# A change to a kernel

A Trainium2 kernel in raw Bass. Each change is traced through the code before it is run; then its result is given, and at the end why.

## The inputs

The reference program's inputs, by name, type and shape:

~~~text
x: float32 [3125, 160]
src: int32 [100000]
dst: int32 [100000]
edge_attr_3: float32 [100000, 3]
edge_attr_4: float32 [100000, 4]
edge_attr_64: float32 [100000, 64]
edge_attr_8: float32 [100000, 8]
node_vec1: float32 [3125, 1]
L0_gnn_Wsc0: float32 [64, 64]
L0_gnn_Wsc1: float32 [32, 32]
L0_gnn_Wl1_0: float32 [64, 64]
L0_gnn_Wl1_1: float32 [32, 32]
L0_gnn_Wfc1: float32 [8, 64]
L0_gnn_Wfc2: float32 [64, 64]
L0_gnn_Wfc3: float32 [64, 192]
L0_gnn_Wl2_s: float32 [96, 64]
L0_gnn_Wl2_v: float32 [96, 32]
L0_gnn_Wa: float32 [96, 1]
L1_gnn_W_skip0: float32 [64, 96]
L1_gnn_W_skip1: float32 [32, 32]
L1_gnn_W_nl0: float32 [64, 64]
L1_gnn_W_nl1: float32 [32, 32]
L1_gnn_W_fc1: float32 [64, 64]
L1_gnn_W_fc2: float32 [64, 224]
L1_gnn_W_out_s: float32 [96, 96]
L1_gnn_W_out_v: float32 [128, 32]
~~~

## The kernel

This version passes the check below. Parts that the changes do not touch are left out, as marked.

~~~python
from contextlib import ExitStack
import concourse.bass as bass
from concourse import mybir
from concourse.alu_op_type import AluOpType as ALU
F32 = mybir.dt.float32
I32 = mybir.dt.int32
ACT = mybir.ActivationFunctionType
AX = mybir.AxisListType
N, E = 3125, 100000
FT = 5
P = 128
NT = -(-N // P)
NP = NT * P
NC = NT // FT
assert NT % FT == 0
S, V = 64, 32
D = S + 3 * V
G = 4
NGRP = -(-E // (P * G))
NGRP += NGRP % 2
TILES = NGRP * G
# ... lines 22 to 35 stand in the diff
ROOT_AT = 10
CHUNK = (0, 32, 160)
WF2_PARTS = ((0, 0, 160, 32), (0, 32, 0, 64), (1, 0, 64, 96), (1, 96, 192, 32),
# ... lines 39 to 46 left out
def since(eng, sem, count):
    if not isinstance(count, int) or count > 0:
        eng.wait_ge(sem, count)
def settled(eng, sem, count, passed):
    since(eng, sem, count)
    if not isinstance(count, int):
        eng.sem_inc(passed, 1)
def steps(eng, total, body, first, unroll):
    first = min(-(-first // unroll) * unroll, total)
    last = max(first, total // unroll * unroll)
# ... lines 57 to 64 left out
def idle_matmuls(pe, bank, square, count, times=4):
    for _ in range(count):
        pe.matmul(bank, square, square.unsqueeze(1).to_broadcast([P, times, P]), start=True, stop=True)
def lagged(s, j, r, lag, unroll):
    return s - lag, j + (r - lag) // unroll, (r - lag) % unroll
def runs(u, total):
    return not isinstance(u, int) or 0 <= u < total
def gnn_kernel(nc, t, out):
    top = ExitStack()
    with top:
        def sb(ctx, name, shape, dt=F32):
            return ctx.enter_context(nc.sbuf_tensor(name, shape, dt))
        def pb(ctx, name, shape, dt=F32):
            return ctx.enter_context(nc.psum_tensor(name, shape, dt))
        def sem(ctx, name):
            return ctx.enter_context(nc.semaphore(name))
        src_f = sb(top, "src_f", [P, TILES])
        rel_f = sb(top, "rel_f", [P, TILES])
        dst_f = sb(top, "dst_f", [P, TILES])
        src_i = sb(top, "src_i", [P, TILES], I32)
        pad_off = sb(top, "pad_off", [P, TILES])
# ... lines 86 to 91 stand in the diff
        f1 = sb(top, "f1", [P, NT, D])
        xres = sb(top, "xres", [P, NT, D])
        a_col = sb(top, "a_col", [P, NT])
        a2_col = sb(top, "a2_col", [P, NT])
        win_ok = sb(top, "win_ok", [P, 1], I32)
        mv = sb(top, "mv", [P, NT, 2])
        rstd = sb(top, "rstd", [P, NT])
        ntmp = sb(top, "ntmp", [P, 2, NT])
        wf1 = sb(top, "wf1", [P, P])
        wf2 = sb(top, "wf2", [P, 3, P])
        ro_raw = sb(top, "ro_raw", [P, 3, 96])
        ro_s = sb(top, "ro_s", [P, 96])
        ro_v = sb(top, "ro_v", [P, 2, 96])
        passed = sem(top, "passed")
        passed_g = sem(top, "passed_g")
        def rows(dram, tile):
            return dram[bass.ds(tile * P, P), :]
# ... lines 109 to 123 stand in the diff
            ones = sb(c1, "ones", [P, P])
            ext = sb(c1, "ext", [P, 6])
            w_s = sb(c1, "w_s", [S, 2, S])
            w_v = sb(c1, "w_v", [96, 2, 96])
            w_s2 = sb(c1, "w_s2", [S, 2, S])
            w_v2 = sb(c1, "w_v2", [96, 2, 96])
            xt_s = sb(c1, "xt_s", [S, NP])
            xt_v = sb(c1, "xt_v", [96, NP])
            frow = sb(c1, "frow", [P, 2, FT, D])
            ps_n = [pb(c1, f"ps_n{i}", [P, 512]) for i in range(2)]
            ps_e = pb(c1, "ps_e", [P, 512])
            idx_in, tile_in, lane_ok = sem(c1, "idx_in"), sem(c1, "tile_in"), sem(c1, "lane_ok")
            dirs_in, dirs_ready, dirs_out, ones_out = (sem(c1, n) for n in ("dirs_in", "dirs_ready", "dirs_out", "ones_out"))
            dsq_done, droot_done = sem(c1, "dsq_done"), sem(c1, "droot_done")
            wn_zero, wn_in, wn_scaled = sem(c1, "wn_zero"), sem(c1, "wn_in"), sem(c1, "wn_scaled")
            x_in, a_in = sem(c1, "x_in"), sem(c1, "a_in")
            xt_in = sem(c1, "xt_in")
            f_out = [sem(c1, f"f_out{i}") for i in range(2)]
            consts = sem(c1, "consts")
            conv, ext_done, cnt_ps = sem(c1, "conv"), sem(c1, "ext_done"), sem(c1, "cnt_ps")
            n_ready, f_ready, res_ready = sem(c1, "n_ready"), sem(c1, "f_ready"), sem(c1, "res_ready")
            zeroed, dv = sem(c1, "zeroed"), sem(c1, "dv")
            block = c1.enter_context(nc.Block())
            @block.sync
            def _(sp):
                sp.dma_start(src_i[:, :], t["src_col"]).then_inc(idx_in, 16)
                sp.dma_start(dst_i[:, :], t["dst_col"]).then_inc(idx_in, 16)
                sp.dma_start(base_i[:, :], t["dst_first"][0:1, :].to_broadcast([P, NGRP])).then_inc(idx_in, 16)
                sp.dma_start(tile_i[:, :], t["tile_first"][0:1, :].to_broadcast([P, TILES])).then_inc(tile_in, 16)
                for k in range(G):
                    sp.dma_start(slot_i[32 * k:32 * k + 32, :],
                                 t["slot_first"][k:k + 1, :].to_broadcast([32, NGRP])).then_inc(tile_in, 16)
# ... lines 156 to 177 left out
            def _(pool):
                pool.memset(w_v[:, :, :], 0.0).then_inc(wn_zero, 1)
# ... lines 180 to 185 stand in the diff
                pool.wait_ge(consts, 2)
                pool.affine_select(out=ident[:, :], in_=ident[:, :], compare_op=ALU.not_equal, fill=1.0,
# ... lines 188 to 196 stand in the diff
                pe.wait_ge(xt_in, 32)
                for u in range(NT):
# ... lines 199 to 201 left out
                    parts = ps_n[r][:, 0:320].rearrange("p (k f) -> p k f", k=2)
                    here = slice(u * P, u * P + P)
                    pe.matmul(parts[:, :, 0:S], xt_s[:, here], w_s2[:, :, :], start=True, stop=True)
                    pe.matmul(parts[:, :, S:D], xt_v[:, here], w_v2[:, :, :], start=True, stop=True).then_inc(n_ready, 1)
# ... lines 206 to 209 left out
            def _(act):
# ... lines 211 to 214 left out
                act.activation(w_s2[:, :, :], w_s[:, :, :], ACT.Copy, scale=1.0 / 8.0).then_inc(wn_scaled, 1)
                act.activation(w_v2[:, :, :], w_v[:, :, :], ACT.Copy, scale=float(V) ** -0.5).then_inc(wn_scaled, 1)
                act.wait_ge(a_in, 16)
                for u in range(NT):
                    m, at = divmod(u, FT)
# ... lines 220 to 227 left out
                    act.activation(frow[:, m % 2, at, :], ps_n[u % 2][:, 0:D], ACT.Copy,
                                   scale=a_col[:, u:u + 1]).then_inc(f_ready, 1)
# ... lines 230 to 236 left out
            def _(dve):
                done = [0]
                def link(ins):
                    done[0] += 1
                    ins.then_inc(dv, 1)
                    dve.wait_ge(dv, done[0])
# ... lines 243 to 245 left out
                dve.tensor_copy(base_f[:, :], base_i[:, :]).then_inc(conv, 1)
                dve.wait_ge(conv, 3)
                link(dve.tensor_tensor(rel_f[:, :].rearrange("p (g k) -> p g k", k=G),
                                       dst_f[:, :].rearrange("p (g k) -> p g k", k=G),
                                       base_f[:, :].unsqueeze(2).to_broadcast([P, NGRP, G]), ALU.subtract))
                dve.wait_ge(a_in, 16)
                dve.tensor_tensor(a2_col[:, :], a_col[:, :], a_col[:, :], ALU.mult)
                link(dve.tensor_reduce(ext[:, 0:1], rel_f[:, :], AX.X, ALU.max))
                link(dve.tensor_reduce(ext[:, 1:2], rel_f[:, :], AX.X, ALU.min))
                link(dve.tensor_scalar(ext[:, 0:1], ext[:, 0:1], float(WIN), None, ALU.is_ge))
# ... lines 256 to 262 stand in the diff
                link(dve.tensor_reduce(ext[:, 4:5], tile_f[:, :], AX.X, ALU.min))
                link(dve.tensor_scalar(ext[:, 3:4], ext[:, 3:4], float(W8), None, ALU.is_ge))
# ... lines 265 to 274 stand in the diff
                    dve.wait_ge(dirs_in, 16 * ROW_PARTS[h][-1] + 16)
                    link(dve.tensor_tensor(sq, dirs[:, 0:n, 0, :], dirs[:, 0:n, 0, :], ALU.mult))
                    link(dve.tensor_tensor(tmp, dirs[:, 0:n, 1, :], dirs[:, 0:n, 1, :], ALU.mult))
                def row_sums(h):
                    n = len(ROW_PARTS[h])
                    sq, tmp = dirn[:, 0, 0:n, :], dirn[:, 1, 0:n, :]
                    link(dve.tensor_tensor(sq, sq, tmp, ALU.add))
                    link(dve.tensor_tensor(tmp, dirs[:, 0:n, 2, :], dirs[:, 0:n, 2, :], ALU.mult))
                    dve.tensor_tensor(sq, sq, tmp, ALU.add).then_inc(dsq_done, 1)
# ... lines 284 to 288 left out
                def row_newton(h):
                    n = len(ROW_PARTS[h])
                    inv, tmp = dirr[:, 0, 0:n, :], dirr[:, 1, 0:n, :]
# ... lines 292 to 300 left out
                for u in range(NT):
                    dve.wait_ge(f_ready, u + 1)
                    dve.scalar_tensor_tensor(xres[:, u, :], ps_n[u % 2][:, D:2 * D], a_col[:, u:u + 1], xres[:, u, :],
                                             ALU.mult, ALU.add).then_inc(res_ready, 1)
                    for h in range(2):
                        at = u - ROOT_AT - 9 * h
# ... lines 307 to 318 left out
        with ExitStack() as cs:
            r_raw = sb(cacc, "r_raw", [P, 5, 96])
            r_s = sb(cacc, "r_s", [P, 2, 65])
            r_v = sb(cacc, "r_v", [P, 4, 96])
            c2 = ExitStack()
            w1 = sb(c2, "w1", [16, P])
            w2 = sb(c2, "w2", [P, P])
            w3 = sb(c2, "w3", [P, 192])
            w3raw = ro_raw[:, 0:2, :].rearrange("p a b -> p (a b)")
            ea8 = sb(c2, "ea8", [16, 2, 256])
            y = f1[:, :, :].rearrange("p a b -> p (a b)")[:, 0:4 * TILES].rearrange("p (a c) -> p a c", c=4)
            h1 = sb(c2, "h1", [P, 2, 256])
# ... lines 331 to 346 stand in the diff
            rz, r_in, r_ok = sem(cs, "rz"), sem(cs, "r_in"), sem(cs, "r_ok")
            z_ok, tab_out, hot_out = sem(cs, "z_ok"), sem(cs, "tab_out"), sem(cs, "hot_out")
            ea8_in = [sem(cs, f"ea8_in{i}") for i in range(2)]
            gath = [sem(cs, f"gath{i}") for i in range(4)]
# ... lines 351 to 356 stand in the diff
            c3 = ExitStack()
            bst = sb(c3, "bst", [P, NT, 6])
# ... lines 359 to 361 left out
            attr_in, sq_done, root_done = sem(cs, "attr_in"), sem(cs, "sq_done"), sem(cs, "root_done")
            square_done = sem(cs, "square_done")
            wnz, wn_in2 = sem(cs, "wnz"), sem(cs, "wn_in2")
# ... lines 365 to 370 left out
            ps_r = [pb(c3, f"ps_r{i}", [P, 512]) for i in range(3)]
            ps_x = [pb(c3, f"ps_x{i}", [P, 4, P]) for i in range(2)]
            ps_y = [pb(c3, f"ps_y{i}", [P, 512]) for i in range(2)]
            ps_idle = pb(c3, "ps_idle", [P, 512])
            r_ready, al_done, xp_done, bs_done, mv_done = (sem(cs, n) for n in ("r_ready", "al_done", "xp_done", "bs_done", "mv_done"))
            ln_var, ln_root, x1_done = sem(cs, "ln_var"), sem(cs, "ln_root"), sem(cs, "x1_done")
            tr_done, xt2_done, y_ready, y_done = (sem(cs, n) for n in ("tr_done", "xt2_done", "y_ready", "y_done"))
            y_out = [sem(cs, f"y_out{i}") for i in range(2)]
# ... lines 379 to 385 stand in the diff
            c4 = ExitStack()
            ea64 = sb(c4, "ea64", [P, 2, 256])
            hid = sb(c4, "hid", [P, 2, 256])
            dst_bc = sb(c4, "dst_bc", [P, 2, P], I32)
            dir_bc = sb(c4, "dir_bc", [P, 2, P])
            src_bc = sb(c4, "src_bc", [P, 2, G, P], I32)
# ... lines 392 to 413 left out
            ea_in = [sem(cs, f"ea_in{i}") for i in range(2)]
            hot_in = [sem(cs, f"hot_in{i}") for i in range(2)]
            tabw_in = [sem(cs, f"tabw_in{i}") for i in range(2)]
            sb_in = [sem(cs, f"sb_in{i}") for i in range(2)]
            tab_in = [sem(cs, f"tab_in{i}") for i in range(NTAB)]
            hot4_done, x_ready, relu_done, w4_ready = (sem(cs, n) for n in ("hot4_done", "x_ready", "relu_done", "w4_ready"))
# ... lines 420 to 441 left out
            def _(sp):
                def load_hot(g, r):
                    since(sp, hot4_done, g - 1)
                    sp.dma_start(dst_bc[:, r, :], t["hot_dst"][bass.ds(g, 1), :, :].squeeze(0)).then_inc(hot_in[r], 16)
                    sp.dma_start(dir_bc[:, r, :], t["hot_dir"][bass.ds(g, 1), :, :].squeeze(0)).then_inc(hot_in[r], 16)
                def load_edges(g, r):
                    sp.dma_start(ea64[:, r, :], t["ea64"][bass.ds(g, 1), :, :].squeeze(0)).then_inc(ea_in[r], 16)
                def load_src(g, r):
                    since(sp, same_done, g - 1)
                    sp.dma_start(src_bc[:, r, :, :].rearrange("p k e -> p (k e)"),
                                 t["src_rows"][bass.ds(g, 1), :].to_broadcast([P, GE])).then_inc(sb_in[r], 16)
# ... lines 453 to 458 left out
                def load_ea8(u, r):
                    since(sp, h1_ready, u - 1)
                    sp.dma_start(ea8[:, r, :], t["ea8"][:, bass.ds(u * 256, 256)]).then_inc(ea8_in[r], 16)
                def load(u, j, r):
                    if r == 0:
                        for tab in t["tabs"]:
                            sp.dma_start(tab[bass.ds(j * ZROWS, ZROWS), :], zrow[:, :]).then_inc(tab_out, 16)
                        two = bass.ds(j * 2, 2)
                        sp.dma_start(t["hot_dst"][two, :, :].rearrange("g (k n) e -> (g k) n e", k=G),
                                     t["dst_rows"][two, :, :].rearrange("g k e -> (g k) e").unsqueeze(1)
                                     .to_broadcast([2 * G, 32, P])).then_inc(hot_out, 16)
                        sp.dma_start(t["hot_dir"][two, :, :].rearrange("g (k n c) e -> (g k) n (c e)", k=G, c=4),
                                     t["sh_rows"][bass.ds(j * 2 * G, 2 * G), :, :].rearrange("k c e -> k (c e)").unsqueeze(1)
                                     .to_broadcast([2 * G, W8, 4 * P])).then_inc(hot_out, 16)
                    if not isinstance(u, int) or u + 1 < NGRP:
# ... lines 474 to 476 left out
                split_steps(sp, NGRP, 0, load, 2, short=1)
                sp.wait_ge(rz, 2)
# ... lines 479 to 488 stand in the diff
                sp.drain().then_inc(joined, 1)
                sp.wait_ge(joined, 5 * 1)
# ... lines 491 to 494 left out
                for c in range(3):
                    q = slice(V * c, V * c + V)
# ... lines 497 to 499 left out
                for h in range(2):
                    q = slice(S * h, S * h + S)
                    sp.dma_start(wf1[q, q], t["L1_gnn_W_fc1"]).then_inc(w_in4, 16)
                    for c, at, lo, n in WF2_PARTS:
                        sp.dma_start(wf2[q, c, at:at + n], t["L1_gnn_W_fc2"][:, lo:lo + n]).then_inc(w_in4, 16)
# ... lines 505 to 509 left out
                sp.dma_start(ro_raw[0:S, 2, 0:V], wov[S:P, :]).then_inc(w_in4, 16)
                sp.dma_start(ro_raw[S:P, 2, V:2 * V], wov[S:P, :]).then_inc(w_in4, 16)
                for u in range(NT):
# ... lines 513 to 519 stand in the diff
                        load_src(0, 0)
                    sp.wait_ge(stage_done, u + 1)
                    sp.dma_start(t["feat"][u * P:u * P + P, :],
                                 fst[:, u % 3, :, :].rearrange("p c f -> p (c f)")).then_inc(feat_out[u % 3], 16)
                    if at == FT - 1:
                        sp.dma_start(tile_rows(t["tabs"][0], m), skrow[:, m % 2, :, :]).then_inc(y_out[m % 2], 16)
                sp.wait_ge(y_out[0], 16 * (-(-NC // 2)))
                sp.wait_ge(y_out[1], 16 * (NC // 2))
                for r in range(3):
                    sp.wait_ge(feat_out[r], 16 * len(range(r, NT, 3)))
                def first_rows(g):
                    _, rows = nc.values_load_multi_w_load_instructions(
# ... lines 532 to 572 left out
            def _(pool):
# ... lines 574 to 578 left out
                pool.iota(pos[:, :], pattern=[[1, WIN]], base=0, channel_multiplier=0,
                          allow_small_or_imprecise_dtypes=True).then_inc(pos_ok, 1)
                def gather(u, j, r):
# ... lines 582 to 586 left out
                    for k in range(G):
                        at = r % 4 * G + k
# ... lines 589 to 599 left out
                pool.iota(pidx[:, :], pattern=[[0, 1]], base=N, channel_multiplier=1,
                          allow_small_or_imprecise_dtypes=True).then_inc(pidx_ok, 1)
                pool.memset(fst[:, :, :, :], 0.0).then_inc(fst_zero, 1)
                pool.wait_ge(fst_zero, 1)
                for u in range(NT):
# ... lines 605 to 612 left out
                    for k in range(3):
# ... lines 614 to 616 left out
                        last = pool.tensor_scalar(fst[:, r, 1 + k, minus:minus + V], row[:, v_minus:v_minus + V],
# ... lines 618 to 621 left out
                pool.iota(lane[:, :], pattern=[[1, P]], base=0, channel_multiplier=0,
                          allow_small_or_imprecise_dtypes=True).then_inc(lane_ok4, 1)
# ... lines 624 to 640 left out
                def root5(m):
                    chunk = slice(m * FT, (m + 1) * FT)
                    first, var, scale, tmp = ntmp[:, 0, chunk], ntmp[:, 1, chunk], rstd[:, chunk], shift[:, chunk]
# ... lines 644 to 648 left out
                    link6(pool.tensor_tensor(scale, first, tmp, ALU.mult))
                    link6(pool.tensor_tensor(tmp, mv[:, chunk, 0], scale, ALU.mult))
# ... lines 651 to 653 left out
                for m in range(NC):
                    root5(m)
            @block.scalar
            def _(act):
# ... lines 658 to 668 stand in the diff
                                   scale=1.0 / 8.0).then_inc(g2_done, 1)
                    if r % 4 == 0 and runs(u + 4, NGRP):
                        since(act, prod_done, u - 8)
# ... lines 672 to 682 stand in the diff
                act.wait_ge(r_ok, 6)
                act.drain().then_inc(joined, 1)
                act.wait_ge(joined, 5 * 1)
                def out_rows(u):
                    m, at = divmod(u, FT)
                    act.wait_ge(y_ready, u + 1)
                    if at == 0 and m >= 2:
# ... lines 690 to 700 stand in the diff
                    act.activation(ntmp[:, 0, tiles], ntmp[:, 1, tiles], ACT.Sqrt).then_inc(ln_root, 1)
                act.wait_ge(attr_in, 16)
                for c, square in enumerate((nrm[:, 0, :], nrm[:, 1, :], rel_f[:, :])):
                    act.activation(square, sh[:, :, c], ACT.Square).then_inc(square_done, 1)
                root(0)
                for m in range(NC):
                    for u in range(m * FT, (m + 1) * FT):
# ... lines 708 to 710 left out
                        act.activation(xt2_v[:, u % 2, :], ps_x[u % 2][0:96, 1, :], ACT.Copy).then_inc(xt2_done, 1)
# ... lines 712 to 720 left out
                inv = 1.0 / 32.0
                act.activation(ro_s[0:V, :], ro_raw[0:V, 0, :], ACT.Copy, scale=inv * 3.0 ** -0.5).then_inc(ro_ok, 1)
                act.activation(ro_s[V:S, :], ro_raw[V:S, 0, :], ACT.Copy, scale=inv).then_inc(ro_ok, 1)
                act.activation(ro_s[S:P, :], ro_raw[S:P, 0, :], ACT.Copy, scale=inv).then_inc(ro_ok, 1)
                for k in range(2):
                    for q in range(4):
                        cross = q == 3 or (k == 1 and q == 1)
                        act.activation(ro_v[V * q:V * q + V, k, :], ro_raw[V * q:V * q + V, 1 + k, :], ACT.Copy,
                                       scale=inv * (2.0 ** -0.5 if cross else 1.0)).then_inc(ro_ok, 1)
# ... lines 730 to 739 left out
                def step(s, j, r):
# ... lines 741 to 744 left out
                    u, uj, ur = lagged(s, j, r, 1, 4)
                    if runs(u, NPAIR):
                        act.wait_ge(o_ready, u + 1)
                        since(act, d_ready, u - 1)
                        act.activation(msg[:, ur % 2, :, 0:96], ps_o[:, :, 0:96], ACT.Copy).then_inc(os_done, 1)
                    u, uj, ur = lagged(s, j, r, 2, 4)
                    if runs(u, NPAIR):
# ... lines 752 to 754 left out
                        act.activation(summed[:, ur, :, :], ps_d[:, :, 0:LW], ACT.Copy).then_inc(sum_done, 1)
# ... lines 756 to 761 left out
                def normalise(m):
                    act.wait_ge(shift_done, m + 1)
                    for u in range(m * FT, (m + 1) * FT):
                        act.activation(orow[:, u, :], orow[:, u, :], ACT.Identity, scale=rstd[:, u:u + 1],
                                       bias=shift[:, u:u + 1]).then_inc(on_done, 1)
                act.activation(shift[:, 0:1], rstd[:, 0:1], ACT.Sigmoid)
                for m in range(NC + 1):
                    if m < NC:
# ... lines 770 to 782 stand in the diff
                pe.wait_ge(w_in, 16 * 6)
                pe.wait_ge(w3_ok, 1)
# ... lines 785 to 792 left out
                def layer3(u, r):
                    pe.wait_ge(g2_done, u + 1)
                    since(pe, prod_done, u - 1)
                    for k in range(G):
                        h = S * (k // 2)
                        last = pe.matmul(ps_w[r][:, k, 0:192], h2[h:h + S, r, P * (k % 2):P * (k % 2) + P],
                                         w3[h:h + S, :], start=True, stop=True)
                    last.then_inc(w_ready, 1)
                def fast():
                    def step(s, j, r):
                        if runs(s, NGRP):
                            layer1(s, r, j)
                        u, _, ur = lagged(s, j, r, 3, 2)
                        if runs(u, NGRP):
                            if isinstance(u, int) and u == NGRP - 1:
# ... lines 808 to 820 stand in the diff
                        layer1(u, r, j)
# ... lines 822 to 830 stand in the diff
                    def update(u):
                        since(pe, xp_done, u - 2)
# ... lines 833 to 842 stand in the diff
                        since(pe, xt2_done, u - 1)
                        pe.transpose(ps_x[u % 2][0:S, 0, :], xres[:, u, 0:S], ident[:, :])
                        pe.transpose(ps_x[u % 2][0:96, 1, :], xres[:, u, S:D], ident[:, :]).then_inc(tr_done, 1)
                    def project(u):
# ... lines 847 to 851 left out
                        pe.matmul(ps_y[r][:, S:D], xt2_v[:, r, :], wn_v[:, 0, :], start=True, stop=True)
                        pe.matmul(ps_y[r][:, D + 96:D + OW], xt2_v[:, r, :], wn_v[:, 1, :], start=True,
# ... lines 854 to 860 stand in the diff
                        if m == 1:
                            pe.wait_ge(wn_in2, 16 * 8)
# ... lines 863 to 874 left out
                def second_layer(gather):
# ... lines 876 to 884 left out
                    def step(s, j, r):
# ... lines 886 to 888 left out
                        if runs(s, NPAIR):
                            pe.wait_ge(relu_done, j * 2 + r // 2 + 1)
                            since(pe, feat_done, s)
                            at = slice(P * (r % 2), P * (r % 2) + P)
                            for c in range(3):
                                for h in range(2):
                                    rows_h = slice(S * h, S * h + S)
                                    last = pe.matmul(ps_w4[:, h, P * c:P * c + P], wf2[rows_h, c, :],
# ... lines 897 to 900 left out
                        u, _, ur = lagged(s, j, r, 1, 4)
                        if runs(u, NPAIR):
                            pe.wait_ge(feat_done, u + 1)
                            since(pe, ov_done, u)
                            for k in range(2):
                                pe.matmul(ps_o[:, k, 0:96], prod[0:96, ur % 2, k, 0, :], ro_s[0:96, :], start=True, stop=True)
                                for c in range(2):
                                    last = pe.matmul(ps_o[:, k, 96 + 64 * c:192 + 64 * c], prod[:, ur % 2, k, 1 + c, :],
                                                     ro_v[:, c, :], start=True, stop=True)
                            last.then_inc(o_ready, 1)
                        u, uj, ur = lagged(s, j, r, 2, 4)
                        if runs(u, NPAIR):
# ... lines 913 to 915 left out
                            for k in range(2):
                                last = pe.matmul(ps_d[:, k, 0:LW], same[:, ur // 2, ur % 2 * 2 + k, :],
# ... lines 918 to 921 left out
                def window_gather(g, r, turn):
                    pe.wait_ge(tabw_in[r], 16 * G * (turn + 1))
                    pe.wait_ge(hot4_done, g + 1)
                    for c in range(3):
                        for k in range(G):
                            rows_k = slice(32 * k, 32 * k + 32)
                            last = pe.matmul(ps_x4[:, k, P * c:P * c + P], tabw[rows_k, r, CHUNK[c]:CHUNK[c] + P], hot[rows_k, r, :], start=True, stop=True)
                    last.then_inc(x_ready, 1)
                def sweep_gather(g, r, turn):
                    for k in range(G):
# ... lines 932 to 941 left out
                        for c in range(3):
                            last = pe.transpose(ps_x4[:, k, P * c:P * c + P], gfeat[:, c, :], ident[:, :])
# ... lines 944 to 967 left out
                for m in range(NC):
# ... lines 969 to 971 left out
                    for n, part in enumerate((tsum[:, m % 2, :, :], tabs[:, m % RING5, 2, :, :], tabs[:, m % RING5, 3, :, :])):
                        if n == 1:
                            pe.wait_ge(tin_b[m], 32)
                        for h in range(2):
                            last = pe.matmul(ps_so[m % 2][:, h, :, :], ident[:, :], part[:, :, 96 * h:96 * h + 96],
                                             start=n == 0, stop=n == 2)
                    last.then_inc(so_ready, 1)
            @block.vector
# ... lines 980 to 1017 stand in the diff
                            base = dve.value_load(base_i[0:1, bass.ds(u, 1)], min_val=0, max_val=N)
# ... lines 1019 to 1037 stand in the diff
                    def link(ins):
                        done[0] += 1
                        ins.then_inc(ch, 1)
                        dve.wait_ge(ch, done[0])
                    dve.wait_ge(pidx_ok, 1)
                    link(dve.tensor_scalar(pad_off[:, :], src_f[:, :], -1.0, pidx[:, :], ALU.mult, ALU.add))
                    def updated(u):
                        here, ps = xres[:, u, :], ps_r[u % 3]
# ... lines 1046 to 1050 left out
                        dve.scalar_tensor_tensor(here[:, S:D], ps[:, 65:161], alpha[:, u:u + 1], here[:, S:D],
                                                 ALU.mult, ALU.add).then_inc(xp_done, 1)
                        dve.wait_ge(xp_done, u + 1)
                        dve.bn_stats(bst[:, u, :], here).then_inc(bs_done, 1)
                    def squares():
                        dve.wait_ge(square_done, 3)
                        link(dve.tensor_tensor(nrm[:, 0, :], nrm[:, 0, :], nrm[:, 1, :], ALU.add))
                        dve.tensor_tensor(nrm[:, 0, :], nrm[:, 0, :], rel_f[:, :], ALU.add).then_inc(sq_done, 1)
# ... lines 1059 to 1069 left out
                    parts = (squares, inverse, newton, directions)
# ... lines 1071 to 1087 left out
                def second_layer(sweep):
# ... lines 1089 to 1121 left out
                    def step(s, j, r):
# ... lines 1123 to 1131 left out
                        u, _, ur = lagged(s, j, r, 1, 4)
                        if runs(u, NPAIR):
                            finish(u, ur)
                        u, _, ur = lagged(s, j, r, 2, 4)
# ... lines 1136 to 1233 left out
def layer_norm_scale(dve, link, ntmp, rstd, root_ready, tiles, turn):
    root, var, scale = ntmp[:, 0, tiles], ntmp[:, 1, tiles], rstd[:, tiles]
# ... lines 1236 to 1241 left out
def split_steps(eng, units, lag, body, unroll=2, short=0):
    first = -(-(lag + 2) // unroll) * unroll
    last = max(first, (units - short) // unroll * unroll)
# ... lines 1245 to 1266 left out
    src, dst = pad(arr["src"], EP, N), pad(arr["dst"], EP, N)
# ... lines 1268 to 1299 left out
~~~

## The check

Each version is built for the chip and then run in the instruction-level simulator with its race detector on. The run must end, and the outputs must be finite and agree with the reference within bounds. A version can fail by a data race, a semaphore race, a deadlock, NaN or inf, wrong values, a read of memory that it has not written, or a refusal by the build. The simulator fills memory that was never written with NaN and refuses most reads of bytes that still belong to an earlier tile.

## Change 1, to the kernel above

~~~diff
--- before.py
+++ after.py
@@ -22,14 +22,15 @@
 EP = TILES * P
 GE = G * P
 WIN = 24
-SWEEP = -(-(N + 1) // WIN)
-ACCW = max(NP, N + WIN, SWEEP * WIN)
+W8 = 8
+SWEEP = -(-(N + 1) // W8)
+ACCW = max(NP, N + WIN, SWEEP * W8 + WIN)
+FEAT = 320
 NTAB = 4
 ZROWS = -(-(N + P) // (NGRP // 2))
 TROWS = NGRP // 2 * ZROWS
 OW = 96 + 96
 GW = S + 5 * V
-W8 = 8
 FW = 288
 LW = OW + 1
 ROW_PARTS = (range(0, 4), range(4, 7))
@@ -86,6 +87,9 @@
         base_i = sb(top, "base_i", [P, NGRP], I32)
         tile_i = sb(top, "tile_i", [P, TILES], I32)
         slot_f = sb(top, "slot_f", [P, NGRP])
+        slot_rel = sb(top, "slot_rel", [P, NGRP])
+        lane_f = sb(top, "lane_f", [P, 1])
+        pos4 = sb(top, "pos4", [P, 4, WIN])
         rank_i = sb(top, "rank_i", [P, 2], I32)
         sh = sb(top, "sh", [P, TILES, 3])
         ident = sb(top, "ident", [P, P])
@@ -109,15 +113,18 @@
         def tile_rows(dram, m):
             return dram[m * FT * P:(m + 1) * FT * P, :].rearrange("(a p) f -> p a f", p=P)
         cacc = ExitStack()
-        acc_a = sb(cacc, "acc_a", [P, 4, ACCW])
-        acc_b = sb(cacc, "acc_b", [96, 1, ACCW])
-        acc_c = sb(cacc, "acc_c", [96, 3, ACCW])
+        acc_a = sb(cacc, "acc_a", [P, 3, ACCW])
+        acc_b = sb(cacc, "acc_b", [P, 1, ACCW])
         with ExitStack() as c1:
             base_f = sb(c1, "base_f", [P, NGRP])
             dst_i = sb(c1, "dst_i", [P, TILES], I32)
             slot_i = sb(c1, "slot_i", [P, NGRP], I32)
             lane_i = sb(c1, "lane_i", [P, 1], I32)
-            lane_f = sb(c1, "lane_f", [P, 1])
+            cidx_i = sb(c1, "cidx_i", [P, 1], I32)
+            cidx_f = sb(c1, "cidx_f", [P, 1])
+            quad = sb(c1, "quad", [P, 4])
+            mask4 = sb(c1, "mask4", [P, 4])
+            posw = sb(c1, "posw", [P, WIN])
             tile_f, spare = pad_off, f1[:, :, :].rearrange("p a b -> p (a b)")
             dirs = spare[0:RP, 0:12 * P].rearrange("p (a c e) -> p a c e", a=4, c=3)
             dirn, dirr = (spare[0:RP, at * P:at * P + 8 * P].rearrange("p (k a e) -> p k a e", k=2, a=4) for at in (12, 20))
@@ -180,6 +187,10 @@
                 pool.memset(ones[:, :], 1.0).then_inc(consts, 1)
                 pool.memset(ident[:, :], 0.0).then_inc(consts, 1)
                 pool.iota(lane_i[:, :], pattern=[[0, 1]], base=0, channel_multiplier=1).then_inc(lane_ok, 1)
+                pool.iota(quad[:, :], pattern=[[1, 4]], base=0, channel_multiplier=0,
+                          allow_small_or_imprecise_dtypes=True).then_inc(lane_ok, 1)
+                pool.iota(posw[:, :], pattern=[[1, WIN]], base=P, channel_multiplier=0,
+                          allow_small_or_imprecise_dtypes=True).then_inc(lane_ok, 1)
                 for k in range(2):
                     pool.iota(rank_i[:, k:k + 1], pattern=[[0, 1]], base=(191 + k) << 23,
                               channel_multiplier=-(1 << 23)).then_inc(lane_ok, 1)
@@ -188,9 +199,8 @@
                                    base=0, pattern=[[-1, P]], channel_multiplier=1).then_inc(consts, 1)
                 pool.memset(acc_a[:, :, :], 0.0).then_inc(zeroed, 1)
                 pool.memset(acc_b[:, :, :], 0.0).then_inc(zeroed, 1)
-                pool.memset(acc_c[:, :, :], 0.0).then_inc(zeroed, 1)
                 pool.wait_ge(consts, 3)
-                pool.wait_ge(zeroed, 3)
+                pool.wait_ge(zeroed, 2)
             @block.tensor
             def _(pe):
                 pe.wait_ge(wn_scaled, 2)
@@ -256,7 +266,7 @@
                 link(dve.tensor_scalar(ext[:, 1:2], ext[:, 1:2], 0.0, None, ALU.is_lt))
                 link(dve.tensor_tensor(ext[:, 2:3], ext[:, 0:1], ext[:, 1:2], ALU.add))
                 dve.wait_ge(tile_in, 16 * (1 + G))
-                dve.wait_ge(lane_ok, 3)
+                dve.wait_ge(lane_ok, 5)
                 link(dve.tensor_copy(tile_f[:, :], tile_i[:, :]))
                 link(dve.tensor_tensor(tile_f[:, :], dst_f[:, :], tile_f[:, :], ALU.subtract))
                 link(dve.tensor_reduce(ext[:, 3:4], tile_f[:, :], AX.X, ALU.max))
@@ -265,10 +275,17 @@
                 link(dve.tensor_scalar(ext[:, 4:5], ext[:, 4:5], 0.0, None, ALU.is_lt))
                 link(dve.tensor_tensor(ext[:, 3:4], ext[:, 3:4], ext[:, 4:5], ALU.add))
                 dve.tensor_tensor(ext[:, 2:3], ext[:, 2:3], ext[:, 3:4], ALU.add).then_inc(ext_done, 1)
+                link(dve.tensor_scalar(cidx_i[:, :], lane_i[:, :], 3, None, ALU.bitwise_and))
+                link(dve.tensor_copy(cidx_f[:, :], cidx_i[:, :]))
+                link(dve.tensor_scalar(mask4[:, :], quad[:, :], cidx_f[:, 0:1], None, ALU.is_equal))
+                link(dve.tensor_tensor(pos4[:, :, :], posw[:, :].unsqueeze(1).to_broadcast([P, 4, WIN]),
+                                       mask4[:, :].unsqueeze(2).to_broadcast([P, 4, WIN]), ALU.mult))
+                link(dve.tensor_scalar(pos4[:, :, :], pos4[:, :, :], -float(P), None, ALU.add))
                 link(dve.tensor_scalar(lane_i[:, :], lane_i[:, :], 2, W8 - 1, ALU.logical_shift_right, ALU.bitwise_and))
                 link(dve.tensor_copy(lane_f[:, :], lane_i[:, :]))
                 link(dve.tensor_copy(slot_f[:, :], slot_i[:, :]))
                 link(dve.tensor_scalar(slot_f[:, :], slot_f[:, :], lane_f[:, 0:1], None, ALU.add))
+                dve.tensor_tensor(slot_rel[:, :], slot_f[:, :], base_f[:, :], ALU.subtract)
                 def row_squares(h):
                     n = len(ROW_PARTS[h])
                     sq, tmp = dirn[:, 0, 0:n, :], dirn[:, 1, 0:n, :]
@@ -331,16 +348,19 @@
             h2 = sb(c2, "h2", [P, 2, 256])
             gat = sb(c2, "gat", [P, 4, G, D])
             pos = sb(c2, "pos", [P, WIN])
-            ohot = sb(c2, "ohot", [P, G, WIN])
-            sel = sb(c2, "sel", [P, 2, G, 4, WIN])
-            ta = sb(c2, "ta", [P, 2, G, 2, S])
-            tb = sb(c2, "tb", [P, 2, G, 3, V])
-            tc = sb(c2, "tc", [P, 2, G, 3, V])
+            ohot = sb(c2, "ohot", [P, G, W8])
+            sel = sb(c2, "sel", [P, 2, G, W8, 4])
+            place = sb(c2, "place", [P, 2, 4, WIN])
+            feats = sb(c2, "feats", [P, 2, G, FEAT])
+            parts = sb(c2, "parts", [P, 2, FEAT])
+            gparts = sb(c2, "gparts", [P, FEAT])
             dcur = sb(c2, "dcur", [P, G])
             ps_h1w, ps_h2w = (pb(c2, n, [P, 512]) for n in ("ps_h1", "ps_h2"))
             ps_h1, ps_h2 = ps_h1w[:, 0:256], ps_h2w[:, 0:256]
             ps_w = [pb(c2, f"ps_w{i}", [P, G, 256]) for i in range(2)]
-            ps_g = [pb(c2, f"ps_g{i}", [P, 512]) for i in range(2)]
+            ps_p = pb(c2, "ps_p", [P, 512])
+            ps_gw = pb(c2, "ps_g", [P, 2, 256])
+            ps_g = [ps_gw[:, i, :] for i in range(2)]
             w_in, w_zero, w3_ok, y_in = sem(cs, "w_in"), sem(cs, "w_zero"), sem(cs, "w3_ok"), sem(cs, "y_in")
             pos_ok = sem(cs, "pos_ok")
             zrow = r_v[0:ZROWS, 0:2, :].rearrange("p a b -> p (a b)")
@@ -351,6 +371,8 @@
             h1_ready, g1_done, h2_ready, g2_done = (sem(cs, n) for n in ("h1_ready", "g1_done", "h2_ready", "g2_done"))
             w_ready, hot_done, sel_ready = (sem(cs, n) for n in ("w_ready", "hot_done", "sel_ready"))
             prod_done, agg_done, acc_done, cur_done = (sem(cs, n) for n in ("prod_done", "agg_done", "acc_done", "cur_done"))
+            part_ready, part_done, place_ready = (sem(cs, n) for n in ("part_ready", "part_done", "place_ready"))
+            gpart_ready, gpart_done = sem(cs, "gpart_ready"), sem(cs, "gpart_done")
             gidx = sb(c2, "gidx", [P, 4, 4 * G], I32)
             gidx_done = sem(cs, "gidx_done")
             c2.close()
@@ -379,7 +401,6 @@
             stage_done, fst_zero, lane_ok4 = (sem(cs, n) for n in ("stage_done", "fst_zero", "lane_ok4"))
             feat_out = [sem(cs, f"feat_out{i}") for i in range(3)]
             wz, w_in4, ro_ok = sem(cs, "wz"), sem(cs, "w_in4"), sem(cs, "ro_ok")
-            diag_done = sem(cs, "diag_done")
             pidx_ok, ch = sem(cs, "pidx_ok"), sem(cs, "ch")
             c3.close()
             cacc.close()
@@ -479,10 +500,10 @@
                 sp.dma_start(r_raw[0:S, 0, 0:S], t["L0_gnn_Wl2_s"][0:S, :]).then_inc(r_in, 16)
                 sp.dma_start(r_raw[0:S, 0, S:S + 1], t["L0_gnn_Wa"][0:S, :]).then_inc(r_in, 16)
                 sp.dma_start(r_raw[S:P, 3, 0:V], t["L0_gnn_Wl2_v"][0:S, :]).then_inc(r_in, 16)
+                sp.dma_start(r_raw[96:P, 1, 0:S], t["L0_gnn_Wl2_s"][S:96, :]).then_inc(r_in, 16)
+                sp.dma_start(r_raw[96:P, 1, S:S + 1], t["L0_gnn_Wa"][S:96, :]).then_inc(r_in, 16)
                 for c in range(3):
                     q = slice(V * c, V * c + V)
-                    sp.dma_start(r_raw[q, 1, 0:S], t["L0_gnn_Wl2_s"][S:96, :]).then_inc(r_in, 16)
-                    sp.dma_start(r_raw[q, 1, S:S + 1], t["L0_gnn_Wa"][S:96, :]).then_inc(r_in, 16)
                     sp.dma_start(r_raw[q, 2, V * c:V * c + V], t["L0_gnn_Wl2_v"][S:96, :]).then_inc(r_in, 16)
                 sp.wait_ge(hot_out, 16 * NGRP)
                 sp.wait_ge(tab_out, 16 * NTAB * (NGRP // 2))
@@ -513,7 +534,6 @@
                     m, at = divmod(u, FT)
                     if u == AHEAD:
                         sp.wait_ge(r_ready, NT)
-                        sp.wait_ge(diag_done, 2 * NC)
                         load_hot(0, 0)
                         load_hot(1, 1)
                         load_edges(0, 0)
@@ -658,11 +678,18 @@
                 act.activation(gidx[:, 0, :], src_i[:, 0:4 * G], ACT.Copy).then_inc(gidx_done, 1)
                 act.wait_ge(w_in, 16 * 6)
                 act.activation(w3[:, :], w3raw[:, :], ACT.Copy, scale=1.0 / 8.0).then_inc(w3_ok, 1)
+                def collect(u, r):
+                    act.wait_ge(part_ready, u + 1)
+                    since(act, agg_done, u - 1)
+                    act.activation(parts[:, r % 2, :], ps_p[:, 0:FEAT], ACT.Copy).then_inc(part_done, 1)
                 def gelus(u, j, r):
                     act.wait_ge(h1_ready, u + 1)
                     since(act, h2_ready, u - 1)
                     act.activation(h1[:, r % 2, :], ps_h1[:, :], ACT.Gelu_apprx_tanh,
                                    scale=8.0 ** -0.5).then_inc(g1_done, 1)
+                    v, _, vr = lagged(u, j, r, 3, 16)
+                    if runs(v, NGRP):
+                        collect(v, vr)
                     act.wait_ge(h2_ready, u + 1)
                     since(act, w_ready, u - 1)
                     act.activation(h2[:, r % 2, :], ps_h2[:, :], ACT.Gelu_apprx_tanh,
@@ -672,11 +699,13 @@
                         act.activation(gidx[:, (r // 4 + 1) % 4, :], src_i[:, bass.ds(u * G + 4 * G, 4 * G)],
                                        ACT.Copy).then_inc(gidx_done, 1)
                 steps(act, NGRP, gelus, 16, 16)
-                act.wait_ge(r_in, 16 * 12)
+                for u in range(NGRP - 3, NGRP):
+                    collect(u, u)
+                act.wait_ge(r_in, 16 * 8)
                 act.wait_ge(tab_out, 16 * NTAB * (NGRP // 2))
                 inv = 3072.0 ** -0.5
                 act.activation(r_s[0:S, 0, :], r_raw[0:S, 0, 0:65], ACT.Copy, scale=inv).then_inc(r_ok, 1)
-                act.activation(r_s[0:96, 1, :], r_raw[0:96, 1, 0:65], ACT.Copy, scale=inv * 3.0 ** -0.5).then_inc(r_ok, 1)
+                act.activation(r_s[96:P, 1, :], r_raw[96:P, 1, 0:65], ACT.Copy, scale=inv * 3.0 ** -0.5).then_inc(r_ok, 1)
                 for c in range(3):
                     act.activation(r_v[S:P, 1 + c, V * c:V * c + V], r_raw[S:P, 3, 0:V], ACT.Copy, scale=inv).then_inc(r_ok, 1)
                 act.activation(r_v[0:96, 0, :], r_raw[0:96, 2, :], ACT.Copy, scale=inv).then_inc(r_ok, 1)
@@ -690,11 +719,6 @@
                         act.wait_ge(y_out[m % 2], 16 * (m // 2))
                     act.activation(f1[:, u, 0:D], ps_y[u % 2][:, 0:D], ACT.Copy)
                     act.activation(skrow[:, m % 2, at, :], ps_y[u % 2][:, D:D + OW], ACT.Copy).then_inc(y_done, 1)
-                for m in range(NC):
-                    cols = slice(m * FT * P, (m + 1) * FT * P)
-                    for c in range(1, 3):
-                        q = slice(V * c, V * c + V)
-                        act.activation(acc_c[q, 0, cols], acc_c[q, c, cols], ACT.Copy).then_inc(diag_done, 1)
                 def root(m):
                     tiles = slice(m * FT, (m + 1) * FT)
                     act.wait_ge(ln_var, m + 1)
@@ -770,13 +794,22 @@
                         gate(m)
                     if m:
                         normalise(m - 1)
-            def window_sums(pe, r, ready):
-                for n, (lhs, hi, lo, up) in enumerate(((ta, P, 0, 4), (tb, 96, 0, 1), (tc, 96, 1, 4))):
-                    for k in range(G):
-                        last = pe.matmul(ps_g[r][0:hi, (n * 4 + lo) * WIN:(n * 4 + up) * WIN],
-                                         lhs[:, r, k, :, :].rearrange("p a b -> p (a b)"),
-                                         sel[:, r, k, lo:up, :].rearrange("p a b -> p (a b)"),
-                                         start=k == 0, stop=k == G - 1)
+            def tile_sums(pe, r, ready):
+                for k in range(G):
+                    last = pe.matmul(ps_p[32 * k:32 * k + 32, 0:FEAT], sel[:, r, k, :, :].rearrange("p w c -> p (w c)"),
+                                     feats[:, r, k, :], start=True, stop=True)
+                last.then_inc(ready, 1)
+            def window_sums(pe, part, at, r, ready):
+                v0, v1 = 2 * S, 2 * S + 96
+                for c in range(3):
+                    pe.matmul(ps_g[r][V * c:V * c + V, 72:96], part[:, v0 + V * c:v0 + V * c + V], at[:, 0, :],
+                              start=True, stop=True)
+                for c in range(3):
+                    pe.matmul(ps_g[r][96:P, 72:96], part[:, v1 + V * c:v1 + V * c + V], at[:, 1 + c, :],
+                              start=c == 0, stop=c == 2)
+                for h in range(2):
+                    last = pe.matmul(ps_g[r][S * h:S * h + S, 0:72], part[:, S * h:S * h + S],
+                                     at[:, h:h + 3, :].rearrange("p c w -> p (c w)"), start=True, stop=True)
                 last.then_inc(ready, 1)
             @block.tensor
             def _(pe):
@@ -808,13 +841,18 @@
                                 idle_matmuls(pe, ps_h1w[:, :], ident[:, :], 4)
                             pe.wait_ge(sel_ready, u + 1)
                             pe.wait_ge(prod_done, u + 1)
-                            since(pe, acc_done, u - 1)
-                            window_sums(pe, ur, agg_done)
+                            since(pe, part_done, u)
+                            tile_sums(pe, ur, part_ready)
                         if runs(s, NGRP):
                             layer2(s, r)
-                        u, _, ur = lagged(s, j, r, 1, 2)
+                        v, _, vr = lagged(s, j, r, 1, 2)
+                        if runs(v, NGRP):
+                            layer3(v, vr)
                         if runs(u, NGRP):
-                            layer3(u, ur)
+                            pe.wait_ge(part_done, u + 1)
+                            pe.wait_ge(place_ready, u + 1)
+                            since(pe, acc_done, u - 1)
+                            window_sums(pe, parts[:, ur, :], place[:, ur, :, :], ur, agg_done)
                     split_steps(pe, NGRP, 3, step)
                 def general():
                     def step(u, j, r):
@@ -822,9 +860,15 @@
                         layer2(u, r)
                         layer3(u, r)
                         settled(pe, prod_done, u + 1, passed)
+                        since(pe, part_done, u)
+                        pe.sem_inc(part_ready, 1)
+                        settled(pe, part_done, u + 1, passed)
                         with pe.Fori(0, SWEEP) as n:
                             pe.wait_ge(sel_ready, u * SWEEP + n + 1)
-                            window_sums(pe, r, agg_done)
+                            tile_sums(pe, r, gpart_ready)
+                            settled(pe, gpart_done, u * SWEEP + n + 1, passed)
+                            pe.wait_ge(place_ready, 1)
+                            window_sums(pe, gparts[:, :], place[:, 0, :, :], r, agg_done)
                             settled(pe, acc_done, u * SWEEP + n + 1, passed)
                     steps(pe, NGRP, step, 4, 2)
                 def nodes():
@@ -833,10 +877,10 @@
                         here = slice(u * P, u * P + P)
                         to_s, to_v = ps_r[u % 3][:, 0:65], ps_r[u % 3][:, 65:161]
                         pe.matmul(to_s, acc_a[:, 0, here], r_s[:, 0, :], start=True, stop=False)
-                        pe.matmul(to_s, acc_c[:, 0, here], r_s[0:96, 1, :], start=False, stop=True)
-                        pe.matmul(to_v, acc_b[:, 0, here], r_v[0:96, 0, :], start=True, stop=False)
+                        pe.matmul(to_s, acc_b[:, 0, here], r_s[:, 1, :], start=False, stop=True)
+                        pe.matmul(to_v, acc_b[:, 0, here], r_v[:, 0, :], start=True, stop=False)
                         for c in range(3):
-                            last = pe.matmul(to_v, acc_a[:, 1 + c, here], r_v[:, 1 + c, :], start=False, stop=c == 2)
+                            last = pe.matmul(to_v, acc_a[:, c, here], r_v[:, 1 + c, :], start=False, stop=c == 2)
                         last.then_inc(r_ready, 1)
                     def turn(u):
                         pe.wait_ge(x1_done, u + 1)
@@ -854,7 +898,6 @@
                                   stop=True).then_inc(y_ready, 1)
                     for m in range(NC + 1):
                         if m < NC:
-                            pe.wait_ge(diag_done, 2 * (m + 1))
                             for u in range(m * FT, (m + 1) * FT):
                                 update(u)
                                 idle_matmuls(pe, ps_idle[:, 0:256], ident[:, :], 1, 2)
@@ -980,38 +1023,40 @@
             def _(dve):
                 dve.wait_ge(pos_ok, 1)
                 dve.wait_ge(y_in, 16)
-                def select(u, r, rel, hot_count):
-                    since(dve, sel_ready, hot_count - 1)
-                    dve.tensor_tensor(ohot[:, :, :], pos[:, :].unsqueeze(1).to_broadcast([P, G, WIN]),
-                                      rel.unsqueeze(2).to_broadcast([P, G, WIN]), ALU.is_equal).then_inc(hot_done, 1)
-                    dve.wait_ge(hot_done, hot_count)
-                    dve.tensor_tensor(sel[:, r, :, :, :], ohot[:, :, :].unsqueeze(2).to_broadcast([P, G, 4, WIN]),
-                                      y[:, bass.ds(u * G, G), :].unsqueeze(3).to_broadcast([P, G, 4, WIN]),
+                def select(u, r, rel, count):
+                    since(dve, sel_ready, count - 1)
+                    dve.tensor_tensor(ohot[:, :, :], pos[:, 0:W8].unsqueeze(1).to_broadcast([P, G, W8]),
+                                      rel.unsqueeze(2).to_broadcast([P, G, W8]), ALU.is_equal).then_inc(hot_done, 1)
+                    dve.wait_ge(hot_done, count)
+                    dve.tensor_tensor(sel[:, r, :, :, :], ohot[:, :, :].unsqueeze(3).to_broadcast([P, G, W8, 4]),
+                                      y[:, bass.ds(u * G, G), :].unsqueeze(2).to_broadcast([P, G, W8, 4]),
                                       ALU.mult).then_inc(sel_ready, 1)
+                def positions(r, slot):
+                    dve.tensor_scalar(place[:, r, :, :], pos4[:, :, :], slot, None, ALU.is_equal).then_inc(place_ready, 1)
                 def products(u, j, r):
                     dve.wait_ge(w_ready, u + 1)
                     dve.wait_ge(gath[r], 16 * G * (j + 1))
                     h = r % 2
-                    dve.tensor_tensor(ta[:, h, :, :, :], ps_w[h][:, :, 0:2 * S].rearrange("p k (a s) -> p k a s", a=2),
+                    dve.tensor_tensor(feats[:, h, :, 0:2 * S].rearrange("p k (a s) -> p k a s", a=2),
+                                      ps_w[h][:, :, 0:2 * S].rearrange("p k (a s) -> p k a s", a=2),
                                       gat[:, r, :, 0:S].unsqueeze(2).to_broadcast([P, G, 2, S]), ALU.mult)
                     gv = gat[:, r, :, S:D].rearrange("p k (c u) -> p k c u", c=3)
-                    for dst, at in ((tb, 2 * S), (tc, 2 * S + V)):
-                        last = dve.tensor_tensor(dst[:, h, :, :, :],
+                    for to, at in ((2 * S, 2 * S), (2 * S + 96, 2 * S + V)):
+                        last = dve.tensor_tensor(feats[:, h, :, to:to + 96].rearrange("p k (c u) -> p k c u", c=3),
                                                  ps_w[h][:, :, at:at + V].unsqueeze(2).to_broadcast([P, G, 3, V]),
                                                  gv, ALU.mult)
                     last.then_inc(prod_done, 1)
                 def add_window(r, base):
-                    for acc, hi, at, n in ((acc_a, P, 0, 4), (acc_b, 96, 4 * WIN, 1), (acc_c, 96, 9 * WIN, 3)):
+                    for acc, at, n in ((acc_a, 0, 3), (acc_b, 72, 1)):
                         part = acc[:, :, bass.ds(base, WIN)]
                         last = dve.tensor_tensor(part, part,
-                                                 ps_g[r][0:hi, at:at + n * WIN].rearrange("p (c w) -> p c w", c=n),
-                                                 ALU.add)
+                                                 ps_g[r][:, at:at + n * WIN].rearrange("p (c w) -> p c w", c=n), ALU.add)
                     last.then_inc(acc_done, 1)
                 def fast():
                     def step(s, j, r):
                         if runs(s, NGRP):
-                            since(dve, agg_done, s - 1)
-                            select(s, r % 2, rel_f[:, bass.ds(s * G, G)], s + 1)
+                            since(dve, part_ready, s - 1)
+                            select(s, r % 2, pad_off[:, bass.ds(s * G, G)], s + 1)
                             products(s, j, r)
                         u, _, ur = lagged(s, j, r, 2, 4)
                         if runs(u, NGRP):
@@ -1019,19 +1064,25 @@
                             dve.wait_ge(agg_done, u + 1)
                             since(dve, acc_done, u)
                             add_window(ur % 2, base)
+                        if runs(s, NGRP):
+                            positions(r % 2, slot_rel[:, bass.ds(s, 1)])
                     split_steps(dve, NGRP, 2, step, 4)
                 def general():
+                    positions(0, lane_f[:, 0:1])
                     def step(u, j, r):
                         since(dve, acc_done, u * SWEEP)
                         products(u, j, r)
                         settled(dve, cur_done, u * (SWEEP + 1), passed)
                         dve.tensor_copy(dcur[:, :], dst_f[:, bass.ds(u * G, G)]).then_inc(cur_done, 1)
+                        settled(dve, part_done, u + 1, passed)
                         with dve.Fori(0, SWEEP) as n:
                             dve.wait_ge(cur_done, u * (SWEEP + 1) + n + 1)
                             select(u, r % 2, dcur[:, :], u * SWEEP + n + 1)
+                            settled(dve, gpart_ready, u * SWEEP + n + 1, passed)
+                            dve.tensor_copy(gparts[:, :], ps_p[:, 0:FEAT]).then_inc(gpart_done, 1)
                             dve.wait_ge(agg_done, u * SWEEP + n + 1)
-                            add_window(r % 2, n * WIN)
-                            dve.tensor_scalar(dcur[:, :], dcur[:, :], float(-WIN), None, ALU.add).then_inc(cur_done, 1)
+                            add_window(r % 2, n * W8)
+                            dve.tensor_scalar(dcur[:, :], dcur[:, :], float(-W8), None, ALU.add).then_inc(cur_done, 1)
                     steps(dve, NGRP, step, 4, 4)
                 def nodes():
                     done = [0]
~~~

### Trace

1. Hunks in order.
- Constants: `W8` moves up; `SWEEP` = ceil(3126/8) = 391; `ACCW` = max(3200, 3149, 3152) = 3200; `FEAT` = 320.
- New top tiles `slot_rel`, `lane_f` (moved), `pos4`.
- `acc_a` becomes [128,3,3200], `acc_b` [128,1,3200], `acc_c` goes; new `cidx_i`, `cidx_f`, `quad`, `mask4`, `posw`.
- Pool: two iotas on `lane_ok`; `zeroed` 3→2.
- DVE: `lane_ok` 3→5; builds `pos4`, `slot_rel`.
- c2: new `place`, `feats`, `parts`, `gparts`; PSUM `ps_p` [P,512] and `ps_gw` [P,2,256], with `ps_g[i]` its halves; five semaphores.
- `diag_done` and the diagonal copies go; the `r_raw` loads change; `r_in` 12→8.
- ACT: `collect` copies `ps_p` to `parts`.
- PE: `tile_sums`, new `window_sums`, changed `fast`, `general`, `update`.
- DVE: `select`, `positions`, `products`, `add_window`, `fast`, `general`.

2. Counts. `lane_ok`: 1 + 2 + 2 = 5, matched. `zeroed`: two memsets, 2. `r_in`: 3 + 2 + 3 = 8, matched. `r_ok` is still 1 + 1 + 3 + 1 = 6. With NGRP = 196, `part_done` gets 193 increments inside `gelus` (v = 0..192) and 3 after it, 196 in all. SBUF shrinks: the accumulators go from 8 to 4 rows of 12800 bytes.

3. PSUM space in c2. `ps_h1w` 1 bank, `ps_h2w` 1, `ps_w` 2 × 4096 bytes = 4 banks, `ps_p` 1, `ps_gw` 2 × 256 × 4 = 2048 bytes = 1. The total is 8 banks and fits. Before the change `ps_g[0]` and `ps_g[1]` had a bank each. Now both lie in one 2 KiB tensor, at bytes 0..1023 and 1024..2047.

4. Can PE write one half of `ps_gw` while DVE reads the other? PE `fast` at step s has u = s−3 and runs `since(pe, acc_done, u - 1)`, then `window_sums(..., ur, agg_done)` into `ps_g[u%2]`. DVE at step s has u = s−2 and runs `dve.wait_ge(agg_done, u + 1)`, then `add_window(ur % 2, base)`, which reads `ps_g[r][:, ...]` on all 128 partitions and increments `acc_done` to u+1.
- u = 0: PE writes half 0, `agg_done` = 1, DVE reads half 0 at its step 2.
- u = 1: `since` with count 0 waits for nothing on `acc_done`. PE writes half 1 with `add_window(0)` not excluded by this line.
- u = 100: PE waits `acc_done >= 99`, which covers `add_window(98)`. `add_window(99)` reads half 1 of the same bank.
This wait alone leaves the pair open, so the other waits in front of `window_sums(u)` are tested next.

5. Indirect order. `window_sums(u)` follows `part_done >= u+1`, `place_ready >= u+1`, `sel_ready`/`prod_done >= u+1`, and the waits of `layer3(s-1)` = `layer3(u+2)`, namely `since(pe, prod_done, u+1)` and `g2_done >= u+3`.
- `place_ready >= u+1` is `positions` of DVE step u, last in that step, behind `add_window(u-2)`.
- `add_window(u-1)` sits in DVE step u+1, after `products(u+1)`. `prod_done >= u+1` is only `products(u)`.
- `g2_done` comes from ACT `gelus(u+2)`. Its DVE-side wait is `prod_done >= u-8` at most, and `collect(u-1)` waits on `part_ready` and `agg_done`, both PE.
- `part_done >= u+1` is `collect(u)` in `gelus(u+3)`, behind `h1_ready >= u+4` and `part_ready >= u+1`, both PE.
- The waits of `layer1` and `layer2` are left out. `layer1(s)` and `layer2(s)` feed ACT, and no printed line ties them to `acc_done`.
In the other direction, `add_window(u-1)` needs from PE `agg_done >= u` and, through `products(u+1)`, `layer3(u+1)`, both of PE step u+2 and so ahead of `window_sums(u)`; it does not follow `window_sums(u)` either. The two are unordered for every u from 1 to 195. The Trainium skill, page "PSUM — Partial Sum Buffer", states that two engines on one bank and quadrant collide even at disjoint columns, and that guarding goes by bank, not by address. The PE writes cover all four quadrants (`[V*c:...]`, `[96:P]`, `[S*h:S*h+S]`) and the DVE read covers all four. This is a bank conflict of TensorE write against VectorE read.

6. `ps_p`. `tile_sums(u)` waits `part_done >= u`, so `collect(u-1)` has finished. `collect(u)` waits `part_ready >= u+1`. All 128 partitions, columns 0..319, are written by the four k matmuls, each into its own quadrant. Closed by `since(pe, part_done, u)`.

7. `parts`, `sel`, `feats`, `place`.
- `parts[u%2]` was last read by `window_sums(u-2)`; `since(act, agg_done, u - 1)` covers it.
- `sel[s%2]` and `feats[s%2]` were read by `tile_sums(s-2)`; `since(dve, part_ready, s - 1)` covers both.
- `place[s%2]` was read by `window_sums(s-2)`; `positions` follows `wait_ge(agg_done, s-1)` in the same step. At s = 0 and 1 the slots are fresh.
- `feats` columns 0..127, 128..223 and 224..319 are all written.

8. Deadlock. PE step s: `tile_sums(s-3)`, then a wait on `collect(s-3)`, which lies in `gelus(s)` after `h1_ready >= s+1`, given by `layer1(s)` at the head of the step. `layer2(s)` needs the first gelu of `gelus(s)`, which precedes `collect`. `layer3(s-1)` needs `products(s-3)`, in DVE step s−3, which follows `add_window(s-5)`, long served. `tile_sums(s-3)` needs `select(s-3)`, which needs `part_ready >= s-4`, given at PE step s−2 or earlier. Tail: steps 196..198 meet the three trailing `collect` calls. No cycle forms.

9. Written bits in `window_sums`. Three single matmuls fill quadrants 0..2 at columns 72..95. The group on quadrant 3 runs start, middle, stop with no other `start=True` on that quadrant between. The two h matmuls follow and overwrite columns 0..71; clearing bits leaves data intact. Columns 0..95 are written on all partitions before `add_window` reads them.

10. Values. `pos4[p,c,w]` is w where c = p&3, else −128; it is built from `lane_i` before the in-place shift. `sel` columns w·4+c give partition 32k+4w+c, matching `lane_f` = (p>>2)&7. `pad_off` still holds `tile_f` = dst − tile_first, and its rewrite in `nodes` comes later on DVE. In `acc_a`, partitions 0..63 use c = 0..2 and partitions 64..127 use c = 1..3. `r_s[:,0]` holds weights on 0..63 and `r_v[:,1+c]` on 64..127, so `acc_a[:, c]` is the right index. Reading `r_s[:, 1, :]` and `r_v[:, 0, :]` over 128 partitions needs the zero fills behind `rz` and `z_ok`, whose lines are left out.

11. Neighbours and removals. The `slot_rel` write follows a `link`, and it is read in the next block. `positions` reads only first-block tiles. The `diag_done` waits guarded `acc_c` alone; `sp.wait_ge(r_ready, NT)` remains for the accumulators. All new matmul operands start at partition 0 of SBUF, with outputs at 0, 32, 64 or 96. The PSUM reads are by ACT and DVE, one PSUM input each. In `general`, `settled(pe, acc_done, ...)` serialises the bank.

12. Forecast. Counts match, space fits, no cycle forms, and the values trace correctly. The fault of steps 4 and 5 stands: `ps_g[0]` and `ps_g[1]` share one bank while the wait `acc_done >= u-1` still assumes two. With `fast` taken, `window_sums(1)` and `add_window(0)` are the first unordered pair. The expected failure is a PSUM bank conflict; a pass would need the detector to judge by bytes only.

Verdict before the run: it fails with a data race (chance of passing: 25 in 100).

### Result

The version failed with a data race.

~~~text
PsumBankConflict: PSUM bank conflict (core 0): PE WRITE(ps_g) and the earlier DVE READ(ps_g) both use PSUM bank 7, partitions 0-31, and nothing orders them: the earlier instruction is DVE instruction #95 and engine PE is only synchronized with DVE instructions through #88.
Prior Instruction I-5995 : DVE TensorTensor out=[dt.float32@acc_b_set:R[DVE_tmp_5996][[3200, 128], [1, 24]]] in=[dt.float32@acc_b_set:R[DVE_tmp_5996][[3200, 128], [1, 24]], dt.float32@ps_g_set+72:[[512, 128], [1, 24]]] op=AluOpType.add  update:S[acc_done]++1
Current Instruction I-3046 :  PE Matmult wait:S[place_ready]>=2 out=[dt.float32@ps_g_set+328:[[512, 32], [1, 24]]] in=[dt.float32@place_set+96:[[192, 128], [1, 24]], dt.float32@parts_set+448:[[640, 128], [1, 32]]] start_tensor_calc=True stop_tensor_calc=True tile_size=(128, 32) tile_position=(0, 0) 
~~~

## Trying a fix

Steps 4 and 5 found it. The DVE read at `ps_g_set+72` is `add_window(0)`, half 0; the PE write at `ps_g_set+328`, that is 256 + 72, is `window_sums(1)`. Bank 7 holds both, so the PE wait must be `acc_done >= u`; eight banks leave no ninth.

~~~diff
--- before.py
+++ after.py
@@ -852,5 +852,5 @@
                             pe.wait_ge(part_done, u + 1)
                             pe.wait_ge(place_ready, u + 1)
-                            since(pe, acc_done, u - 1)
+                            since(pe, acc_done, u)
                             window_sums(pe, parts[:, ur, :], place[:, ur, :, :], ur, agg_done)
                     split_steps(pe, NGRP, 3, step)
~~~

`window_sums(u)` now follows `add_window(u-1)`, and `add_window(u)` follows `window_sums(u)` through `agg_done`. No cycle forms: `add_window(s-4)` runs in DVE step s-2 and needs `layer3(s-2)` and `window_sums(s-4)`, both from PE step s-1. Bank and increment counts are unchanged. The remaining risk is `general`, where PE awaits `collect(u)` although `gelus(u+3)` needs a later `layer1`; a check of that branch would deadlock. Chance of passing: 77 in 100.

The patched version passed the check.

The run confirms that ordering `window_sums(u)` behind `add_window(u-1)` clears the conflict; it was not run on a chip. The patch cures the fault and keeps the change, giving up the overlap of the TensorE write with the VectorE add on the other half. It does not mend the wait cycle in `general`: the printed lines still form it if `layer1(u)`, whose body is left out, gives the increment `h1_ready` = u+1, so the pass suggests only that the check did not take that branch. The absence of a cycle in `fast` also rests on the left-out bodies of `layer1` and `layer2`.

## Why change 1 failed

The rule comes from the Trainium skill, page "PSUM — Partial Sum Buffer": two engines on one bank and quadrant collide even at disjoint columns. Before the change, `ps_g` was two `[P, 512]` tensors with a bank each, and that separation protected the lag of `since(pe, acc_done, u - 1)`. By the same page a chip would raise `PSUM_COLLISION` and return mostly wrong reads when the accesses overlap (not run).

The trace in hindsight. Steps 3 to 5 decided it, and step 12 named the reported pair.

Step 8 is false at "No cycle forms": it traced `fast` only. In `general` with u = 0, PE waits `part_done >= 1`, given by `collect(0)` in `gelus(3)` behind `h1_ready >= 4`, while PE has issued no `layer1` past `layer1(0)`. Neither run showed this. The patched version keeps these waits. Dropping them alone would be no mend, for the three trailing `collect` calls read `ps_p`, which `tile_sums` of the last step writes with no order between them. Step 12 repeats the claim that no cycle forms.

Step 8 is also false where `products(s-3)` follows `add_window(s-5)`: in DVE step s−3 the products come first, and the last add before them is `add_window(s-6)`. That adds no cycle.

Step 5 gives the ACT wait as `prod_done >= u-8` at most, but in `gelus(u+2)` the printed line waits for u−6. That still covers no `add_window(u-1)`, so its conclusion holds. Step 5 rested on the left-out waits of `layer1` and `layer2`, step 10 on the left-out zero fills behind `rz` and `z_ok`.

The result settles the closing doubt of step 12: the detector judges by bank, not by bytes.

To carry over. When two double-buffer slots in PSUM are merged into one 2 KiB tensor, recheck the producer's wait: a lag of two slots (`u - 1`) lets TensorE write one half while VectorE reads the other, in the same bank and quadrant.
